# A change to a kernel

A Trainium2 kernel in raw Bass. Each change is traced through the code before it is run; then its result is given, and at the end why.

## The inputs

From the reference program:

~~~python
kernel_name = 'mk_lm_tower_d1_tok_ids512_r4_e4caa2'
~~~

The reference program's inputs, by name, type and shape:

~~~text
x: int32 [8, 256]
L0_tok_pos_table: float32 [512, 128]
L0_tok_nest_table: float32 [16, 128]
L0_tok_seg_table: float32 [8, 128]
L0_tok_W: float32 [384, 128]
L0_attn_W1: float32 [512, 128]
L0_attn_b1: float32 [512]
L0_attn_ln_g: float32 [128]
L0_attn_ln_b: float32 [128]
L0_attn_W2: float32 [128, 128]
L0_attn_b2: float32 [128]
L0_ffn_expert_weights: float32 [1024, 2]
L0_ffn_expert_indices: int32 [1024, 2]
L0_ffn_w1: float32 [8, 128, 512]
L0_ffn_w2: float32 [8, 512, 128]
~~~

## The kernel

This version passes the check below. Parts that the changes do not touch are left out, as marked.

~~~python
import concourse.bass as bass
from concourse import mybir
from contextlib import ExitStack
F32, BF16, I32 = mybir.dt.float32, mybir.dt.bfloat16, mybir.dt.int32
ALU = mybir.AluOpType
ACT = mybir.ActivationFunctionType
P = 128
B, S, D = 8, 256, 128
CH = S // P
NC = B * CH
H, HD = 8, 16
NEST, SEG = 16, 8
PIECES = ((0, 0), (0, 1), (1, 0), (0, 2), (1, 1), (2, 0))
KS = HD * len(PIECES)
SC = S + P
HALVES = ((0, 2, 4, 6), (1, 3, 5, 7))
E, FF = 8, 512
# ... lines 18 to 25 stand in the diff
    with ctx:
        def sb(name, shape, dt=F32):
            return ctx.enter_context(nc.sbuf_tensor(name, shape, dt))
        def pb(name):
            return ctx.enter_context(nc.psum_tensor(name, [P, 512], F32))
        def sem(name):
            return ctx.enter_context(nc.semaphore(name))
        ident = sb("ident", [P, P])
        ids = sb("ids", [B, S], I32)
# ... lines 35 to 38 left out
        W1_sb = sb("W1_sb", [P, 4, D])
        W2_sb = sb("W2_sb", [P, D])
        rows6 = sb("rows6", [6, P])
        cols6 = sb("cols6", [P, 6])
        b1_cols, g_col, b_col = cols6[:, 0:4], cols6[:, 4:5], cols6[:, 5:6]
        W1T = sb("W1T", [P, 4, P])
        W2T = sb("W2T", [P, D])
        posT = sb("posT", [P, CH, P])
        tabT = sb("tabT", [P, 2, P])
        PW = sb("PW", [P, CH, D])
        raw = sb("raw", [P, 3, D])
# ... lines 50 to 52 left out
        ones_bf = sb("ones_bf", [P, P], BF16)
        cmpf = sb("cmpf", [B, 7, S])
        delta = sb("delta", [B, S])
        depth = sb("depth", [B, S])
        lowest = sb("lowest", [B, S])
        nestf = sb("nestf", [B, S])
        segf = sb("segf", [B, S])
        segi = sb("segi", [B, S], I32)
        segi8 = sb("segi8", [B, S], I32)
        zeroB = sb("zeroB", [B, S])
# ... lines 63 to 70 left out
        h_all = sb("h_all", [P, NC, D])
# ... lines 72 to 75 left out
        mhalf = sb("mhalf", [P, MC])
# ... lines 77 to 79 left out
        qkp = [sb(f"qkp{i}", [P, 2, 2, S], BF16) for i in range(3)]
        qkr = sb("qkr", [P, 2, 2, S])
        stacks = sb("stacks", [KS, R, 2, H, S], BF16)
# ... lines 83 to 89 stand in the diff
        ve2 = sb("ve2", [P, CH])
        rs2 = sb("rs2", [P, CH])
# ... lines 92 to 120 stand in the diff
        block = ctx.enter_context(nc.Block())
        @block.sync
        def _(sp):
# ... lines 124 to 139 left out
            def stack(b):
                q = b % 2
                if b >= 2:
                    sp.wait_ge(stk[(b - 2) % R], 16 * NDMA * ((b - 2) // R + 1))
                for piece in range(3):
                    sp.wait_ge(s[("p1_s", "p2_s", "p3_s")[piece]], b + 1)
                    sp.dma_start(bounce[q, piece], qkp[piece][:, q, :, :]).then_inc(bounced[piece], 16)
                if b >= R:
                    sp.wait_ge(s["scores_ps"], 4 * (b - R + 1))
                for piece in range(3):
                    sp.wait_ge(bounced[piece], 16 * (b + 1))
                    for slot, pair in enumerate(PIECES):
                        for side in range(2):
                            if pair[side] == piece:
                                sp.dma_start(stacks[HD * slot:HD * (slot + 1), b % R, side, :, :],
                                             bounce[q, piece, :, side, :].rearrange("(h r) s -> r h s", r=HD)).then_inc(stk[b % R], 16)
# ... lines 156 to 177 stand in the diff
            g.iota(rowi[:, :], pattern=[[0, 1]], base=0, channel_multiplier=1).then_inc(s["rows"], 1)
            pool.wait_ge(s["sel0"], 1)
            v = sel[:, :, :, :].rearrange("k t b (q r) -> k t b q r", r=32)
            for t in range(2):
                for r in range(3):
                    g.memset(v[:, t, :, r, 16 * t:16 * t + (NEST, SEG)[t]], 1.0).then_inc(s["sel0"], 1)
            pool.wait_ge(s["sel0"], 7)
            for t in range(2):
# ... lines 186 to 191 stand in the diff
                g.tensor_tensor(rs1[:, q, :], ve1[:, q, :], mhalf[:, 0:CH], ALU.pow).then_inc(s["rs1_s"], 1)
# ... lines 193 to 199 stand in the diff
                pool.wait_ge(s["ve2_s"], b + 1)
                g.tensor_tensor(rs2[:, :], ve2[:, :], mhalf[:, 0:CH], ALU.pow).then_inc(s["rs2_s"], 1)
            def gated(b):
# ... lines 203 to 231 stand in the diff
                q = b % 2
                act.wait_ge(s["qk_ps"], b + 1)
                if b >= 2:
# ... lines 235 to 238 left out
            def gate_v(b):
# ... lines 240 to 245 left out
                src = PROJ[:, S:2 * S].rearrange("p (c j e r) -> p c j e r", c=CH, e=2, r=HD)
                for e in range(2):
                    a.activation(vpad[:, q, :, e::2, HD * e:HD * e + HD], src[:, :, :, e, :], ACT.Silu).then_inc(s["v_ready"], 1)
# ... lines 249 to 259 stand in the diff
                if b:
                    act.wait_ge(s["o_ps"], b)
                a.activation(oT[:, :], OTB[:, 0:S], ACT.Copy).then_inc(s["ot_ready"], 1)
            def affine(b):
                act.wait_ge(s["xot_ps"], b + 1)
                if b:
                    act.wait_ge(s["z_ready"], b)
                a.activation(xa[:, :], OUTC[:, S:2 * S], ACT.Identity, scale=g_col, bias=b_col).then_inc(s["xa_ready"], 1)
# ... lines 268 to 298 stand in the diff
            v.memset(mhalf[:, :], -0.5).then_inc(s["consts"], 1)
# ... lines 300 to 320 stand in the diff
            dve.wait_ge(s["dep"], 1)
            v.tensor_tensor_scan(lowest[:, :], depth[:, :], zeroB[:, :], 0.0, ALU.min, ALU.min).then_inc(s["low"], 1)
            dve.wait_ge(s["low"], 1)
            v.tensor_tensor(nestf[:, :], depth[:, :], lowest[:, :], ALU.subtract).then_inc(s["nst"], 1)
            dve.wait_ge(s["nst"], 1)
            v.tensor_scalar(code[:, 0, :], nestf[:, :], 0.0, float(NEST - 1), ALU.max, ALU.min).then_inc(s["code_ready"], 1)
            dve.wait_ge(s["sgi"], 3)
            v.tensor_copy(code[:, 1, :], segi8[:, :]).then_inc(s["code_ready"], 1)
            dve.wait_ge(s["rows"], 1)
            v.tensor_scalar(row32[:, :], rowi[:, :], 31, None, ALU.bitwise_and).then_inc(s["idx_ready"], 1)
            dve.wait_ge(s["idx_ready"], 1)
            v.tensor_copy(rowf[:, :], row32[:, :]).then_inc(s["idx_ready"], 1)
            dve.wait_ge(s["idx_ready"], 2)
# ... lines 334 to 352 stand in the diff
            dve.wait_ge(s["pc1"], 1)
            v.tensor_tensor(rest[:, :, :], raw[:, :, :], rhs_pieces[:, :, :], ALU.subtract).then_inc(s["pc2"], 1)
            dve.wait_ge(s["pc2"], 1)
            v.tensor_copy(rhs_pieces[32:64, :, :], rest[32:64, :, :])
            v.tensor_copy(piece2[64:96, :, :], rest[64:96, :, :]).then_inc(s["pc3"], 1)
            dve.wait_ge(s["pc3"], 1)
# ... lines 359 to 368 stand in the diff
                dve.wait_ge(s["embed_ps"], b + 1)
                v.tensor_tensor(hb, XB[:, 0:S].rearrange("p (c n) -> p c n", c=CH), PW[:, :, :], ALU.add).then_inc(s["h_ready"], 1)
                dve.wait_ge(s["h_ready"], b + 1)
# ... lines 372 to 377 left out
                v.tensor_scalar(ve1[:, q, :], mv1[:, q, :, 1], EPS, None, ALU.add).then_inc(s["ve1_s"], 1)
# ... lines 379 to 390 left out
                v.tensor_copy(xT[:, b % 2, :], XB[:, S:2 * S]).then_inc(s["xt_ready"], 1)
# ... lines 392 to 404 left out
            def stats2(b):
                dve.wait_ge(s["o_ps"], b + 1)
                for c in range(CH):
                    v.bn_stats(bst2[:, c, :], OUTC[:, P * c:P * c + P]).then_inc(s["st2"], 1)
                for c in range(CH):
                    dve.wait_ge(s["st2"], CH * b + c + 1)
                    v.bn_aggr(mv2[:, c, :], bst2[:, c, :]).then_inc(s["mv2_s"], 1)
                dve.wait_ge(s["mv2_s"], CH * (b + 1))
                v.tensor_scalar(ve2[:, :], mv2[:, :, 1], EPS, None, ALU.add).then_inc(s["ve2_s"], 1)
            def normalise2(b):
                dve.wait_ge(s["rs2_s"], b + 1)
                if b:
                    dve.wait_ge(s["xot_ps"], b)
                for c in range(CH):
                    v.tensor_scalar(xo[:, c, :], OUTC[:, P * c:P * c + P], mv2[:, c, 0:1], rs2[:, c:c + 1],
                                    ALU.subtract, ALU.mult).then_inc(s["xo_ready"], 1)
            def residual(b):
# ... lines 422 to 428 stand in the diff
            split(0)
            normalise(1)
# ... lines 431 to 483 stand in the diff
            tr = nc.tensor.transpose
            pe.wait_ge(s["ident_ready"], 1)
            pe.wait_ge(s["small_in"], 48)
            pe.wait_ge(s["pos_in"], 16)
            tr(XB[:, 0:NEST], nest_sb[:, :], ident[0:NEST, 0:NEST])
            tr(XB[:, 16:16 + SEG], seg_sb[:, :], ident[0:SEG, 0:SEG])
            pe.wait_ge(s["cols_in"], 48)
            tr(XB[:, 24:30], rows6[:, :], ident[0:6, 0:6])
# ... lines 492 to 506 stand in the diff
                for b in (2 * n, 2 * n + 1):
                    dst = bank[SCORE[n]][:, S * (b % 2):S * (b % 2) + S]
                    mm(dst, sel[:, 0, b, :], code[:, 0, :], start=True, stop=False)
                    last = mm(dst, sel[:, 1, b, :], code[:, 1, :], start=False, stop=True)
                last.then_inc(s["code_ps"], 1)
            def embed(b):
# ... lines 513 to 518 left out
                for c in range(CH):
                    last = mm(XB[:, P * c:P * c + P], onehot[:, b, P * c:P * c + P], rhs_pieces[:, 0, :], start=True, stop=True)
                last.then_inc(s["embed_ps"], 1)
            def transpose_x(b):
                pe.wait_ge(s["xn_ready"], CH * (b + 1))
                pe.wait_ge(s["h_ready"], b + 1)
                for c in range(CH):
                    last = tr(XB[:, S + P * c:S + P * c + P], xn[:, b % 2, c, :], ident[:, :])
# ... lines 527 to 536 left out
            def project_gv(b):
                pe.wait_ge(s["qk_ready"], 2 * (b + 1))
                mm(PROJ[:, 0:S], W1T[:, 0, :], xT[:, b % 2, :], start=True, stop=True)
                for c in range(CH):
                    dst = PROJ[:, S + P * c:S + P * c + P]
                    mm(dst, xT[:, b % 2, P * c:P * c + P], W1T[:, 3, :], start=True, stop=False)
                    last = mm(dst, ones_bf[:, :], rhs_pieces[:, 1, :], start=False, stop=True)
                last.then_inc(s["gv_ps"], 1)
            def scores(b, n):
                G, q = 4 * b + n, b % R
# ... lines 547 to 551 left out
                for k, h in enumerate(HALVES[n // 2][2 * (n % 2):2 * (n % 2) + 2]):
                    dst, kk, qq = bank[SCORE[i + k]], stacks[:, q, 1, h, :], stacks[:, q, 0, h, :]
                    mm(dst[:, P:SC], kk[:, 0:P], qq, start=True, stop=True)
                    last = mm(dst[:, 0:P], kk[:, P:S], qq[:, P:S], start=True, stop=True)
                last.then_inc(s["scores_ps"], 1)
            def attend(b, half):
                q = b % R
                pe.wait_ge(s["masked"], 4 * b + 2 * half + 2)
                if half == 0:
                    pe.wait_ge(s["v_ready"], 2 * (b + 1))
                    if b:
# ... lines 563 to 569 stand in the diff
                last.then_inc(s["av_done"], 1)
            def transpose_o(b):
                pe.wait_ge(s["ot_ready"], b + 1)
                if b:
                    pe.wait_ge(s["h2_ready"], b)
                for c in range(CH):
                    last = tr(OUTC[:, P * c:P * c + P], oT[:, P * c:P * c + P], ident[:, :])
                last.then_inc(s["o_ps"], 1)
            def transpose_xo(b):
                pe.wait_ge(s["xo_ready"], CH * (b + 1))
                for c in range(CH):
                    last = tr(OUTC[:, S + P * c:S + P * c + P], xo[:, c, :], ident[:, :])
                last.then_inc(s["xot_ps"], 1)
            def out_proj(b):
                pe.wait_ge(s["z_ready"], b + 1)
                for c in range(CH):
                    dst = OUTC[:, P * c:P * c + P]
                    mm(dst, z[:, P * c:P * c + P], W2T[:, :], start=True, stop=False)
# ... lines 588 to 594 stand in the diff
            project_qk(0)
            project_gv(0)
            transpose_x(1)
            embed(2)
# ... lines 599 to 663 stand in the diff
def kernel(**inputs):
    import numpy as np
# ... lines 666 to 678 left out
~~~

## The check

Each version is built for the chip and then run in the instruction-level simulator with its race detector on. The run must end, and the outputs must be finite and agree with the reference within bounds. A version can fail by a data race, a semaphore race, a deadlock, NaN or inf, wrong values, a read of memory that it has not written, or a refusal by the build. The simulator fills memory that was never written with NaN and refuses most reads of bytes that still belong to an earlier tile.

## Change 1, to the kernel above

~~~diff
--- before.py
+++ after.py
@@ -18,8 +18,13 @@
 FC = FF // P
 TM = 1024
 MC = TM // P
-TT = 512
+TOPK = 2
+NA = TM * TOPK
+NB = (NA + E * (P - 1)) // P
+ROW = D + 2
+NOBODY = 1 << 20
 EPS = 1e-5
+PR = 8
 R = 4
 def build(nc, x, pos_table, nest_table, seg_table, tok_W, W1, b1, ln_g, ln_b, W2, b2, route_w, route_e, w1, w2, out):
     ctx = ExitStack()
@@ -83,7 +88,7 @@
         bounce = nc.dram_tensor("bounce", (2, 3, P, 2, S), BF16, kind="Internal").ap()
         gate = sb("gate", [P, R, S])
         vpad = sb("vpad", [P, R, CH, H, 32])
-        probs = sb("probs", [P, 4, 2, SC])
+        probs = sb("probs", [P, PR, 2, SC])
         oT = sb("oT", [P, S])
         bst2 = sb("bst2", [P, CH, 6])
         mv2 = sb("mv2", [P, CH, 2])
@@ -92,29 +97,60 @@
         xo = sb("xo", [P, CH, D])
         xa = sb("xa", [P, S])
         z = sb("z", [P, S])
-        w1_sb = sb("w1_sb", [P, E, FF])
-        w2_sb = sb("w2_sb", [P, E, FC, D])
-        re_i = sb("re_i", [P, MC, 2], I32)
-        re_f = sb("re_f", [P, MC, 2])
-        rw = sb("rw", [P, MC, 2])
-        coef = sb("coef", [P, 2, E, MC])
-        coefs = sb("coefs", [P, E, MC])
+        upper = sb("upper", [P, P], BF16)
+        re_i = sb("re_i", [P, MC, TOPK], I32)
+        re_f = sb("re_f", [P, MC * TOPK])
+        rw = sb("rw", [P, MC, TOPK])
+        chosen = sb("chosen", [P, E, MC * TOPK])
+        restart = sb("restart", [P, E, MC * TOPK])
+        rank = sb("rank", [P, E, MC * TOPK])
+        count_bf = sb("count_bf", [P, E], BF16)
+        zeros8 = sb("zeros8", [P, E])
+        prefix = sb("prefix", [P, 2, E])
+        full_i = sb("full_i", [P, E], I32)
+        blocks_i = sb("blocks_i", [P, E], I32)
+        blocks = sb("blocks", [P, E])
+        ends = sb("ends", [P, E])
+        starts = sb("starts", [P, E])
+        offset = sb("offset", [P, E])
+        place = sb("place", [P, E, MC * TOPK])
+        placed = sb("placed", [P, E, MC * TOPK])
+        slot_f = sb("slot_f", [P, MC * TOPK])
+        slot = sb("slot", [P, MC * TOPK], I32)
+        block_no = sb("block_no", [P, NB, E])
+        passed = sb("passed", [P, NB, E])
+        owner_f = sb("owner_f", [P, NB])
+        owner7 = sb("owner7", [P, NB])
+        owner = sb("owner", [P, NB], I32)
         bst3 = sb("bst3", [P, MC, 6])
         mv3 = sb("mv3", [P, MC, 2])
         ve3 = sb("ve3", [P, MC])
         rs3 = sb("rs3", [P, MC])
-        xm = sb("xm", [P, MC, D])
-        xmT = sb("xmT", [P, TM])
-        hid = sb("hid", [P, 2, FC, TT])
+        xrow = sb("xrow", [P, MC, TOPK, ROW])
+        xb = sb("xb", [P, NB, ROW])
+        xbT = sb("xbT", [P, NB * P])
+        w1s = [sb(f"w1s{i}", [P, FF]) for i in range(2)]
+        w2_sb = sb("w2_sb", [P, E * FC * D])
+        hid = [sb(f"hid{i}", [P, FF]) for i in range(2)]
+        yw = [sb(f"yw{i}", [P, D]) for i in range(2)]
+        spent = probs[:, :, :, :].rearrange("p g a n -> p (g a n)")
+        yb = spent[:, 0:NA // P * D].rearrange("p (c k d) -> p c k d", k=TOPK, d=D)
+        ysum = spent[:, NA // P * D:NA // P * D + MC * D].rearrange("p (c d) -> p c d", d=D)
+        slots_dram = nc.dram_tensor("slots_dram", (NB * P, ROW), F32, kind="Internal").ap()
+        y_dram = nc.dram_tensor("y_dram", (NA, D), F32, kind="Internal").ap()
         bank = [pb(f"bank{i}") for i in range(8)]
         SCORE, PROJ, OUTC, OTB, XB = (0, 1, 2, 3), bank[4], bank[5], bank[6], bank[7]
-        names = """ids_in small_in cols_in attnw_in bias_in pos_in rts_in w1_in w2_in ident0 ident_ready sel0 sel_ready
-        consts rows idx_ready cmp del dep low nst sgi sgf code_ready tab0 tr_ps tabs_ready w1t_ps w1t_ready pw_ps pw_ready nw_ps raw0 raw_ready
-        pc1 pc2 pc3 pc4 pieces_ready code_ps onehot_ready embed_ps h_ready st1 mv1_s ve1_s rs1_s xn_ready xt_ps xt_ready
+        names = """ids_in small_in cols_in attnw_in bias_in pos_in rts_in w2_in ident0 ident_ready sel0 sel_ready upper0 upper_ready
+        consts rows idx_ready o_cnt c_cnt del dep low nst sgi sgf code_ready tab0 tr_ps tabs_ready w1t_ps w1t_ready pw_ps pw_ready raw0 raw_ready
+        pc1 pc2 pc3 pieces_ready code_ps onehot_ready embed_ps h_ready st1 mv1_s ve1_s rs1_s xn_ready xt_ps xt_ready
         qk_ps qk_ready gv_ps g_ready v_ready p1_s r1_s p2_s p3_s scores_ps probs_ready masked av_done ot_ready o_ps st2 mv2_s ve2_s rs2_s
-        xo_ready xot_ps xa_ready z_ready y_ps h2_ready stored vz cf0 cf1 coef_ready st3 mv3_s ve3_s rs3_s xm_ready xmt_ps xmt_ready
-        hid_ps hid_ready ye_ps acc_ready"""
+        xo_ready xot_ps xa_ready z_ready y_ps h2_ready stored vz
+        e_f chosen_s restart_s ranked counted prefix_ps prefix_ready rnd blocks_s slots_ready owner_ready
+        xb0 slots_cleared rows_meta st3 mv3_s ve3_s rs3_s xm_ready scattered xb_in xbt_ps xbt_ready
+        hid_ps hid_ready ye_ps yw_ready y_stored yb_in ysum_ready out_ready"""
         s = {n: sem(n) for n in names.split()}
+        w1_in = [sem("w1_in_even"), sem("w1_in_odd")]
+        y_out = [sem("y_out_even"), sem("y_out_odd")]
         stk = [sem(f"stacks_in{i}") for i in range(R)]
         bounced = [sem(f"bounced{i}") for i in range(3)]
         NDMA = 2 * len(PIECES)
@@ -156,22 +192,48 @@
             def store(b):
                 sp.wait_ge(s["h2_ready"], b + 1)
                 sp.dma_start(out[b].rearrange("(c p) d -> p c d", p=P), h_all[:, CH * b:CH * b + CH, :]).then_inc(s["stored"], 16)
+            sp.wait_ge(s["xb0"], 2)
+            sp.dma_start(slots_dram.rearrange("(i p) n -> p i n", p=P), xb[:, :, :]).then_inc(s["slots_cleared"], 16)
             stack(0)
-            sp.dma_start(w1_sb[:, :, :], w1.rearrange("e p f -> p e f")).then_inc(s["w1_in"], 16)
-            sp.dma_start(w2_sb[:, :, :, :].rearrange("p e c d -> p (e c) d"), w2.rearrange("e (c p) d -> p (e c) d", p=P)).then_inc(s["w2_in"], 16)
-            for b in range(1, B):
+            stack(1)
+            sp.dma_start(w2_sb[:, :].rearrange("p (g d) -> p g d", d=D), w2.rearrange("e (c p) d -> p (e c) d", p=P)).then_inc(s["w2_in"], 16)
+            for b in range(2, B):
                 stack(b)
             for b in range(TM // S, B):
                 store(b)
-            for c in range(MC):
-                sp.wait_ge(s["acc_ready"], (E - 1) * MC + c + 1)
-                sp.dma_start(out[c // CH, P * (c % CH):P * (c % CH) + P, :], h_all[:, c, :]).then_inc(s["stored"], 16)
-            sp.wait_ge(s["stored"], 16 * (B - TM // S + MC))
+            def stage(i, q, first):
+                if not first:
+                    sp.wait_ge(s["hid_ps"], i - 1)
+                e = sp.value_load(owner[0:1, bass.ds(i, 1)], min_val=0, max_val=E - 1)
+                sp.dma_start(w1s[q][:, :], w1[bass.ds(e, 1)].rearrange("a p f -> (a p) f")).then_inc(w1_in[q], 16)
+            sp.wait_ge(s["owner_ready"], 1)
+            stage(0, 0, True)
+            stage(1, 1, True)
+            sp.wait_ge(s["scattered"], 16 * MC * TOPK)
+            for n in range(0, NB, 4):
+                m = min(4, NB - n)
+                sp.dma_start(xb[:, n:n + m, :], slots_dram[P * n:P * (n + m), :].rearrange("(i p) n -> p i n", p=P)).then_inc(s["xb_in"], 16)
+                sp.wait_ge(s["xb_in"], 16 * (n // 4 + 1))
+            with sp.Fori(2, NB - 2, 2) as i:
+                stage(i, 0, False)
+                stage(i + 1, 1, False)
+            if NB % 2:
+                stage(NB - 1, (NB - 1) % 2, False)
+            for q in range(2):
+                sp.wait_ge(y_out[q], 16 * ((NB + 1 - q) // 2))
+            for n in range(0, MC, 2):
+                sp.dma_start(yb[:, n:n + 2, :, :], y_dram[TOPK * P * n:TOPK * P * (n + 2), :].rearrange("(c p k) d -> p c k d", p=P, k=TOPK)).then_inc(s["yb_in"], 16)
+                sp.wait_ge(s["yb_in"], 16 * (n // 2 + 1))
+            for n in range(0, MC, 2):
+                sp.wait_ge(s["out_ready"], n // 2 + 1)
+                sp.dma_start(out[n // 2].rearrange("(c p) d -> p c d", p=P), ysum[:, n:n + 2, :]).then_inc(s["stored"], 16)
+            sp.wait_ge(s["stored"], 16 * B)
         @block.gpsimd
         def _(pool):
             g = nc.gpsimd
             g.memset(ident[:, :], 0.0).then_inc(s["ident0"], 1)
             g.memset(sel[:, :, :, :], 0.0).then_inc(s["sel0"], 1)
+            g.memset(upper[:, :], 1.0).then_inc(s["upper0"], 1)
             pool.wait_ge(s["ident0"], 1)
             g.affine_select(out=ident[:, :], in_=ident[:, :], compare_op=ALU.not_equal, fill=1.0, base=0,
                             pattern=[[-1, P]], channel_multiplier=1).then_inc(s["ident_ready"], 1)
@@ -186,6 +248,16 @@
                 g.affine_select(out=sel[:, t, :, :], in_=sel[:, t, :, :], compare_op=ALU.is_equal, fill=0.0, base=0,
                                 pattern=[[1, B], [0, P]], channel_multiplier=-1).then_inc(s["sel_ready"], 1)
             g.memset(vpad[:, :, :, :, :], 0.0).then_inc(s["vz"], 1)
+            pool.wait_ge(s["upper0"], 1)
+            g.affine_select(out=upper[:, :], in_=upper[:, :], compare_op=ALU.is_gt, fill=0.0, base=0,
+                            pattern=[[1, P]], channel_multiplier=-1).then_inc(s["upper_ready"], 1)
+            g.memset(xb[:, :, :], 0.0).then_inc(s["xb0"], 1)
+            pool.wait_ge(s["xb0"], 1)
+            g.memset(xb[:, :, D:D + 1].bitcast(I32), NOBODY).then_inc(s["xb0"], 1)
+            g.iota(block_no[:, :, :], pattern=[[1, NB], [0, E]], base=0, channel_multiplier=0, allow_small_or_imprecise_dtypes=True).then_inc(s["rows"], 1)
+            g.iota(xrow[:, :, :, D:D + 1].bitcast(I32), pattern=[[TOPK * P, MC], [1, TOPK], [0, 1]], base=0, channel_multiplier=TOPK).then_inc(s["rows_meta"], 1)
+            pool.wait_ge(s["rts_in"], 32)
+            g.tensor_copy(xrow[:, :, :, D + 1:D + 2], rw[:, :, :]).then_inc(s["rows_meta"], 1)
             def rstd1(b):
                 q = b % 2
                 pool.wait_ge(s["ve1_s"], b + 1)
@@ -193,7 +265,7 @@
             def mask(b, n):
                 G = 4 * b + n
                 pool.wait_ge(s["probs_ready"], G + 1)
-                a = probs[:, G % 4, :, 0:2 * P]
+                a = probs[:, G % PR, :, 0:2 * P]
                 g.affine_select(out=a, in_=a, compare_op=ALU.is_ge, fill=0.0, base=0,
                                 pattern=[[0, 2], [0, 2], [1, P]], channel_multiplier=-1).then_inc(s["masked"], 1)
             def rstd2(b):
@@ -203,29 +275,67 @@
                 pool.wait_ge(s["xa_ready"], b + 1)
                 if b:
                     pool.wait_ge(s["y_ps"], b)
-                g.tensor_tensor(z[:, :], xa[:, :], gate[:, b % 4, :], ALU.mult).then_inc(s["z_ready"], 1)
+                g.tensor_tensor(z[:, :], xa[:, :], gate[:, b % R, :], ALU.mult).then_inc(s["z_ready"], 1)
+            def rstd3(b):
+                pool.wait_ge(s["ve3_s"], b + 1)
+                g.tensor_tensor(rs3[:, CH * b:CH * b + CH], ve3[:, CH * b:CH * b + CH], mhalf[:, 0:CH], ALU.pow).then_inc(s["rs3_s"], 1)
+            def scatter(n):
+                c, k = n // TOPK, n % TOPK
+                pool.wait_ge(s["xm_ready"], c + 1)
+                if n == 0:
+                    pool.wait_ge(s["slots_ready"], 1)
+                    pool.wait_ge(s["slots_cleared"], 16)
+                    pool.wait_ge(s["rows_meta"], 2)
+                g.indirect_dma_start(slots_dram, bass.IndirectOffsetOnAxis(ap=slot[:, n:n + 1].bitcast(mybir.dt.uint32), axis=0),
+                                     xrow[:, c, k, :], None).then_inc(s["scattered"], 16)
             pool.wait_ge(s["consts"], 1)
             for b in range(3):
                 rstd1(b)
-            for b in range(B + 1):
+            sent = 0
+            for b in range(B + 2):
+                if b >= 2:
+                    gated(b - 2)
                 if b < B:
                     mask(b, 0)
-                if b >= 1:
+                    mask(b, 1)
+                if 1 <= b <= B:
                     rstd2(b - 1)
                 if b < B:
-                    mask(b, 1)
                     mask(b, 2)
-                if b >= 1:
-                    gated(b - 1)
                 if b + 3 < B:
                     rstd1(b + 3)
+                if 2 <= b < 2 + TM // S:
+                    rstd3(b - 2)
                 if b < B:
                     mask(b, 3)
-            pool.wait_ge(s["ve3_s"], 1)
-            g.tensor_tensor(rs3[:, :], ve3[:, :], mhalf[:, :], ALU.pow).then_inc(s["rs3_s"], 1)
+                while sent < min(2 * TOPK * max(b - 2, 0), MC * TOPK, 3 * max(b - 2, 0)):
+                    scatter(sent)
+                    sent += 1
+            assert sent == MC * TOPK
+            def scatter_y(i, q):
+                pool.wait_ge(s["yw_ready"], i + 1)
+                number = xb[:, i, D:D + 1]
+                g.indirect_dma_start(y_dram, bass.IndirectOffsetOnAxis(ap=number.bitcast(mybir.dt.uint32), axis=0),
+                                     yw[q][:, :], None, bounds_check=NA - 1, oob_is_err=False).then_inc(y_out[q], 16)
+            for i in range(NB):
+                scatter_y(i, i % 2)
         @block.scalar
         def _(act):
             a = nc.scalar
+            a.preload_act_table(ACT.Silu)
+            act.wait_ge(s["tr_ps"], 1)
+            act.wait_ge(s["tab0"], 1)
+            for r in range(3):
+                a.activation(tabT[:, 0, 32 * r:32 * r + NEST], XB[:, 0:NEST], ACT.Copy)
+                a.activation(tabT[:, 1, 32 * r + 16:32 * r + 16 + SEG], XB[:, 16:16 + SEG], ACT.Copy)
+            a.activation(cols6[:, :], XB[:, 24:30], ACT.Copy)
+            a.activation(posT[:, :, :], XB[:, 256:512].rearrange("p (c n) -> p c n", c=CH), ACT.Copy).then_inc(s["tabs_ready"], 1)
+            act.wait_ge(s["pw_ps"], 1)
+            a.activation(raw[:, 0, :], XB[:, 256:256 + D], ACT.Copy).then_inc(s["raw_ready"], 1)
+            a.activation(PW[:, :, :], XB[:, 0:256].rearrange("p (c n) -> p c n", c=CH), ACT.Copy).then_inc(s["pw_ready"], 1)
+            act.wait_ge(s["w1t_ps"], 1)
+            a.activation(W1T[:, :, :], PROJ[:, :].rearrange("p (k n) -> p k n", k=4), ACT.Copy).then_inc(s["w1t_ready"], 1)
+            a.activation(W2T[:, :], OUTC[:, 0:D], ACT.Copy).then_inc(s["w1t_ready"], 1)
             act.wait_ge(s["tabs_ready"], 1)
             act.wait_ge(s["vz"], 1)
             def project(b):
@@ -249,11 +359,11 @@
             def silu(b, n):
                 G = 4 * b + n
                 act.wait_ge(s["scores_ps"], G + 1)
-                if G >= 4:
-                    act.wait_ge(s["av_done"], G // 2 - 1)
+                if G >= PR:
+                    act.wait_ge(s["av_done"], (G - PR) // 2 + 1)
                 i = 2 * (G % 2)
                 for k in range(2):
-                    last = a.activation(probs[:, G % 4, k, :], bank[SCORE[i + k]][:, 0:SC], ACT.Silu, scale=HD ** -0.5)
+                    last = a.activation(probs[:, G % PR, k, :], bank[SCORE[i + k]][:, 0:SC], ACT.Silu, scale=HD ** -0.5)
                 last.then_inc(s["probs_ready"], 1)
             def evac_o(b):
                 act.wait_ge(s["av_done"], 2 * b + 2)
@@ -268,31 +378,34 @@
             for b in range(2):
                 project(b)
                 gate_v(b)
-            for b in range(B + 1):
-                if b >= 1:
-                    evac_o(b - 1)
+            for b in range(B + 2):
+                if b >= 2:
+                    affine(b - 2)
                 if b < B:
                     silu(b, 0)
                     silu(b, 1)
                 if b + 2 < B:
                     project(b + 2)
+                if 1 <= b <= B:
+                    evac_o(b - 1)
                 if b < B:
                     silu(b, 2)
-                if b >= 1:
-                    affine(b - 1)
                 if b + 2 < B:
                     gate_v(b + 2)
                 if b < B:
                     silu(b, 3)
-            u = 0
-            for e in range(E):
-                for t in range(TM // TT):
-                    act.wait_ge(s["hid_ps"], FC * (u + 1))
-                    if u >= 2:
-                        act.wait_ge(s["ye_ps"], (TT // P) * (u - 1))
-                    for f in range(FC):
-                        a.activation(hid[:, u % 2, f, :], bank[f][:, :], ACT.Gelu).then_inc(s["hid_ready"], 1)
-                    u += 1
+            def gelu(i, q, first):
+                act.wait_ge(s["hid_ps"], i + 1)
+                if not first:
+                    act.wait_ge(s["ye_ps"], i - 1)
+                a.activation(hid[q][:, :], bank[q][:, :], ACT.Gelu).then_inc(s["hid_ready"], 1)
+            gelu(0, 0, True)
+            gelu(1, 1, True)
+            with act.Fori(2, NB - 2, 2) as i:
+                gelu(i, 0, False)
+                gelu(i + 1, 1, False)
+            if NB % 2:
+                gelu(NB - 1, (NB - 1) % 2, False)
         @block.vector
         def _(dve):
             v = nc.vector
@@ -300,21 +413,29 @@
             v.memset(tabT[:, :, :], 0.0).then_inc(s["tab0"], 1)
             v.memset(raw[:, 1:3, :], 0.0).then_inc(s["raw0"], 1)
             v.memset(ones_bf[:, :], 1.0)
+            v.memset(zeros8[:, :], 0.0)
             v.memset(zeroB[:, :], 0.0).then_inc(s["consts"], 1)
             dve.wait_ge(s["ids_in"], 16)
-            for n, c in enumerate((40, 123, 91, 41, 125, 93)):
-                v.tensor_scalar(cmpf[:, n, :], ids[:, :], float(c), None, ALU.is_equal)
-            v.tensor_scalar(cmpf[:, 6, :], ids[:, :], 39990.0, None, ALU.is_gt).then_inc(s["cmp"], 1)
-            dve.wait_ge(s["cmp"], 1)
-            v.tensor_reduce(delta[:, :], cmpf[:, 0:3, :].rearrange("p n s -> p s n"), mybir.AxisListType.X, ALU.add).then_inc(s["del"], 1)
-            v.tensor_reduce(nestf[:, :], cmpf[:, 3:6, :].rearrange("p n s -> p s n"), mybir.AxisListType.X, ALU.add).then_inc(s["del"], 1)
-            dve.wait_ge(s["consts"], 2)
-            v.tensor_tensor_scan(segf[:, :], cmpf[:, 6, :], zeroB[:, :], 0.0, ALU.add, ALU.add).then_inc(s["sgi"], 1)
-            dve.wait_ge(s["del"], 2)
-            v.tensor_tensor(delta[:, :], delta[:, :], nestf[:, :], ALU.subtract).then_inc(s["del"], 1)
+            opens, closes = (40, 91, 123), (41, 93, 125)
+            v.tensor_scalar(cmpf[:, 6, :], ids[:, :], 39990.0, None, ALU.is_gt).then_inc(s["sgf"], 1)
+            for n in range(3):
+                for sign, codes, done in ((0, opens, "o_cnt"), (3, closes, "c_cnt")):
+                    if n == 0:
+                        v.tensor_scalar(cmpf[:, sign, :], ids[:, :], float(codes[0]), None, ALU.is_equal).then_inc(s[done], 1)
+                    else:
+                        dve.wait_ge(s[done], n)
+                        v.scalar_tensor_tensor(cmpf[:, sign + n, :], ids[:, :], float(codes[n]), cmpf[:, sign + n - 1, :],
+                                               ALU.is_equal, ALU.add).then_inc(s[done], 1)
+                if n == 0:
+                    dve.wait_ge(s["consts"], 2)
+                    dve.wait_ge(s["sgf"], 1)
+                    v.tensor_tensor_scan(segf[:, :], cmpf[:, 6, :], zeroB[:, :], 0.0, ALU.add, ALU.add).then_inc(s["sgi"], 1)
+            dve.wait_ge(s["o_cnt"], 3)
+            dve.wait_ge(s["c_cnt"], 3)
+            v.tensor_tensor(delta[:, :], cmpf[:, 2, :], cmpf[:, 5, :], ALU.subtract).then_inc(s["del"], 1)
             dve.wait_ge(s["sgi"], 1)
             v.tensor_copy(segi[:, :], segf[:, :]).then_inc(s["sgi"], 1)
-            dve.wait_ge(s["del"], 3)
+            dve.wait_ge(s["del"], 1)
             v.tensor_tensor_scan(depth[:, :], delta[:, :], zeroB[:, :], 0.0, ALU.add, ALU.add).then_inc(s["dep"], 1)
             dve.wait_ge(s["sgi"], 2)
             v.tensor_scalar(segi8[:, :], segi[:, :], 7, None, ALU.bitwise_and).then_inc(s["sgi"], 1)
@@ -334,19 +455,6 @@
             v.tensor_scalar(rowge[:, :], rowf[:, :], 16.0, -16.0, ALU.is_ge, ALU.mult).then_inc(s["idx_ready"], 1)
             dve.wait_ge(s["idx_ready"], 3)
             v.tensor_tensor(rowcode[:, :], rowf[:, :], rowge[:, :], ALU.add).then_inc(s["idx_ready"], 1)
-            dve.wait_ge(s["tr_ps"], 1)
-            dve.wait_ge(s["tab0"], 1)
-            for r in range(3):
-                v.tensor_copy(tabT[:, 0, 32 * r:32 * r + NEST], XB[:, 0:NEST])
-                v.tensor_copy(tabT[:, 1, 32 * r + 16:32 * r + 16 + SEG], XB[:, 16:16 + SEG])
-            v.tensor_copy(cols6[:, :], XB[:, 24:30])
-            v.tensor_copy(posT[:, :, :], XB[:, 256:512].rearrange("p (c n) -> p c n", c=CH)).then_inc(s["tabs_ready"], 1)
-            dve.wait_ge(s["w1t_ps"], 1)
-            v.tensor_copy(W1T[:, :, :], PROJ[:, :].rearrange("p (k n) -> p k n", k=4)).then_inc(s["w1t_ready"], 1)
-            v.tensor_copy(W2T[:, :], OUTC[:, 0:D]).then_inc(s["w1t_ready"], 1)
-            dve.wait_ge(s["pw_ps"], 1)
-            v.tensor_copy(PW[:, :, :], XB[:, 0:256].rearrange("p (c n) -> p c n", c=CH)).then_inc(s["pw_ready"], 1)
-            v.tensor_copy(raw[:, 0, :], XB[:, 256:256 + D]).then_inc(s["raw_ready"], 1)
             dve.wait_ge(s["raw_ready"], 1)
             dve.wait_ge(s["bias_in"], 96)
             v.tensor_copy(rhs_pieces[:, :, :], raw[:, :, :]).then_inc(s["pc1"], 1)
@@ -359,10 +467,12 @@
             v.tensor_tensor(rhs_pieces[64:96, :, :], rest[64:96, :, :], piece2[64:96, :, :], ALU.subtract)
             v.memset(rhs_pieces[96:128, :, :], 0.0).then_inc(s["pieces_ready"], 1)
             dve.wait_ge(s["idx_ready"], 4)
-            for n in range(B // 2):
+            def spread(n):
                 dve.wait_ge(s["code_ps"], n + 1)
                 v.tensor_scalar(onehot[:, 2 * n:2 * n + 2, :], bank[SCORE[n]][:, :].rearrange("p (b s) -> p b s", b=2),
                                 rowcode[:, 0:1], None, ALU.is_equal).then_inc(s["onehot_ready"], 1)
+            spread(0)
+            dve.wait_ge(s["pw_ready"], 1)
             def embed(b):
                 q = b % 2
                 hb = h_all[:, CH * b:CH * b + CH, :]
@@ -422,7 +532,65 @@
                 hb = h_all[:, CH * b:CH * b + CH, :]
                 dve.wait_ge(s["y_ps"], b + 1)
                 v.tensor_tensor(hb, OUTC[:, 0:S].rearrange("p (c n) -> p c n", c=CH), hb, ALU.add).then_inc(s["h2_ready"], 1)
+            def stats3(b):
+                dve.wait_ge(s["h2_ready"], b + 1)
+                for c in range(CH * b, CH * b + CH):
+                    v.bn_stats(bst3[:, c, :], h_all[:, c, :]).then_inc(s["st3"], 1)
+                for c in range(CH * b, CH * b + CH):
+                    dve.wait_ge(s["st3"], c + 1)
+                    v.bn_aggr(mv3[:, c, :], bst3[:, c, :]).then_inc(s["mv3_s"], 1)
+                dve.wait_ge(s["mv3_s"], CH * (b + 1))
+                v.tensor_scalar(ve3[:, CH * b:CH * b + CH], mv3[:, CH * b:CH * b + CH, 1], EPS, None, ALU.add).then_inc(s["ve3_s"], 1)
+            def normalise3(b):
+                dve.wait_ge(s["rs3_s"], b + 1)
+                for c in range(CH * b, CH * b + CH):
+                    for k in range(TOPK):
+                        last = v.tensor_scalar(xrow[:, c, k, 0:D], h_all[:, c, :], mv3[:, c, 0:1], rs3[:, c:c + 1],
+                                               ALU.subtract, ALU.mult)
+                    last.then_inc(s["xm_ready"], 1)
+            def route():
+                NJ = MC * TOPK
+                dve.wait_ge(s["rts_in"], 32)
+                v.tensor_copy(re_f[:, :], re_i[:, :, :].rearrange("p c k -> p (c k)")).then_inc(s["e_f"], 1)
+                v.memset(restart[:, :, :], 1.0).then_inc(s["restart_s"], 1)
+                dve.wait_ge(s["e_f"], 1)
+                for e in range(E):
+                    last = v.tensor_scalar(chosen[:, e, :], re_f[:, :], float(e), None, ALU.is_equal)
+                last.then_inc(s["chosen_s"], 1)
+                dve.wait_ge(s["restart_s"], 1)
+                v.memset(restart[:, :, 0:1], 0.0).then_inc(s["restart_s"], 1)
+                dve.wait_ge(s["restart_s"], 2)
+                dve.wait_ge(s["chosen_s"], 1)
+                v.tensor_tensor_scan(rank[:, :, :].rearrange("p e j -> p (e j)"), restart[:, :, :].rearrange("p e j -> p (e j)"),
+                                     chosen[:, :, :].rearrange("p e j -> p (e j)"), 0.0, ALU.mult, ALU.add).then_inc(s["ranked"], 1)
+                dve.wait_ge(s["ranked"], 1)
+                v.tensor_copy(count_bf[:, :], rank[:, :, NJ - 1]).then_inc(s["counted"], 1)
+                dve.wait_ge(s["prefix_ps"], 1)
+                v.tensor_copy(prefix[:, :, :], bank[3][:, 0:2 * E].rearrange("p (a e) -> p a e", a=2)).then_inc(s["prefix_ready"], 1)
+                dve.wait_ge(s["prefix_ready"], 1)
+                steps = 0
+                def then(ins):
+                    nonlocal steps
+                    steps += 1
+                    ins.then_inc(s["rnd"], 1)
+                    dve.wait_ge(s["rnd"], steps)
+                then(v.tensor_scalar(full_i[:, :], prefix[:, 1, :], float(P - 1), None, ALU.add))
+                then(v.tensor_scalar(blocks_i[:, :], full_i[:, :], P.bit_length() - 1, None, ALU.arith_shift_right))
+                then(v.tensor_copy(blocks[:, :], blocks_i[:, :]))
+                then(v.tensor_tensor_scan(ends[:, :], blocks[:, :], zeros8[:, :], 0.0, ALU.add, ALU.add))
+                then(v.tensor_tensor(starts[:, :], ends[:, :], blocks[:, :], ALU.subtract))
+                then(v.scalar_tensor_tensor(offset[:, :], starts[:, :], float(P), prefix[:, 0, :], ALU.mult, ALU.add))
+                then(v.tensor_tensor(place[:, :, :], rank[:, :, :], offset[:, :].unsqueeze(2).to_broadcast([P, E, NJ]), ALU.add))
+                then(v.tensor_tensor(placed[:, :, :], place[:, :, :], chosen[:, :, :], ALU.mult))
+                then(v.tensor_reduce(slot_f[:, :], placed[:, :, :].rearrange("p e j -> p j e"), mybir.AxisListType.X, ALU.add))
+                v.tensor_scalar(slot[:, :], slot_f[:, :], -1.0, None, ALU.add).then_inc(s["slots_ready"], 1)
+                dve.wait_ge(s["rows"], 2)
+                then(v.tensor_tensor(passed[:, :, :], block_no[:, :, :], ends[:, :].unsqueeze(1).to_broadcast([P, NB, E]), ALU.is_ge))
+                then(v.tensor_reduce(owner_f[:, :], passed[:, :, :], mybir.AxisListType.X, ALU.add))
+                v.tensor_scalar(owner[:, :], owner_f[:, :], float(E - 1), None, ALU.min).then_inc(s["owner_ready"], 1)
             embed(0)
+            for n in range(1, B // 2):
+                spread(n)
             normalise(0)
             evac_x(0)
             embed(1)
@@ -431,53 +599,46 @@
             evac_x(1)
             embed(2)
             split(1)
-            for b in range(B + 1):
+            route()
+            for b in range(B + 2):
                 if b + 2 < B:
                     normalise(b + 2)
                     evac_x(b + 2)
-                if b >= 1:
-                    stats2(b - 1)
+                if b >= 2:
+                    residual(b - 2)
+                if 2 <= b < 2 + TM // S:
+                    stats3(b - 2)
                 if b + 2 < B:
                     split(b + 2)
-                if b >= 1:
-                    normalise2(b - 1)
+                if 1 <= b <= B:
+                    stats2(b - 1)
                 if b + 3 < B:
                     embed(b + 3)
-                if b >= 1:
-                    residual(b - 1)
-            dve.wait_ge(s["rts_in"], 32)
-            v.tensor_copy(re_f[:, :, :], re_i[:, :, :]).then_inc(s["cf0"], 1)
-            dve.wait_ge(s["cf0"], 1)
-            for e in range(E):
-                for k in range(2):
-                    v.scalar_tensor_tensor(coef[:, k, e, :], re_f[:, :, k], float(e), rw[:, :, k], ALU.is_equal, ALU.mult).then_inc(s["cf1"], 1)
-            dve.wait_ge(s["cf1"], 2 * E)
-            v.tensor_tensor(coefs[:, :, :], coef[:, 0, :, :], coef[:, 1, :, :], ALU.add).then_inc(s["coef_ready"], 1)
-            dve.wait_ge(s["h2_ready"], TM // S)
-            for c in range(MC):
-                v.bn_stats(bst3[:, c, :], h_all[:, c, :]).then_inc(s["st3"], 1)
-            for c in range(MC):
-                dve.wait_ge(s["st3"], c + 1)
-                v.bn_aggr(mv3[:, c, :], bst3[:, c, :]).then_inc(s["mv3_s"], 1)
-            dve.wait_ge(s["mv3_s"], MC)
-            v.tensor_scalar(ve3[:, :], mv3[:, :, 1], EPS, None, ALU.add).then_inc(s["ve3_s"], 1)
-            dve.wait_ge(s["rs3_s"], 1)
-            for c in range(MC):
-                v.tensor_scalar(xm[:, c, :], h_all[:, c, :], mv3[:, c, 0:1], rs3[:, c:c + 1],
-                                ALU.subtract, ALU.mult).then_inc(s["xm_ready"], 1)
-            for n in range(2):
-                dve.wait_ge(s["xmt_ps"], n + 1)
-                v.tensor_copy(xmT[:, TT * n:TT * n + TT], bank[4 + n][:, :]).then_inc(s["xmt_ready"], 1)
-            dve.wait_ge(s["coef_ready"], 1)
-            n = 0
-            for e in range(E):
-                for c in range(MC):
-                    dve.wait_ge(s["ye_ps"], n + 1)
-                    if e:
-                        dve.wait_ge(s["acc_ready"], n + 1 - MC)
-                    v.scalar_tensor_tensor(h_all[:, c, :], bank[4 + n % 4][:, 0:D], coefs[:, e, c:c + 1], h_all[:, c, :],
-                                           ALU.mult, ALU.add).then_inc(s["acc_ready"], 1)
-                    n += 1
+                if 2 <= b < 2 + TM // S:
+                    normalise3(b - 2)
+                if 1 <= b <= B:
+                    normalise2(b - 1)
+            for n in range(0, NB, 4):
+                m = min(4, NB - n)
+                dve.wait_ge(s["xbt_ps"], n // 4 + 1)
+                v.tensor_copy(xbT[:, P * n:P * (n + m)], bank[4 + (n // 4) % 2][:, 0:P * m]).then_inc(s["xbt_ready"], 1)
+            def weigh(i, q, first):
+                dve.wait_ge(s["ye_ps"], i + 1)
+                if not first:
+                    dve.wait_ge(y_out[q], (i - q) * 8)
+                v.tensor_scalar(yw[q][:, :], bank[6 + q][:, 0:D], xb[:, bass.ds(i, 1), D + 1], None, ALU.mult).then_inc(s["yw_ready"], 1)
+            weigh(0, 0, True)
+            weigh(1, 1, True)
+            with dve.Fori(2, NB - 2, 2) as i:
+                weigh(i, 0, False)
+                weigh(i + 1, 1, False)
+            weigh(NB - 1, 0, False)
+            for n in range(0, MC, 2):
+                dve.wait_ge(s["yb_in"], 16 * (n // 2 + 1))
+                v.tensor_tensor(ysum[:, n:n + 2, :], yb[:, n:n + 2, 0, :], yb[:, n:n + 2, 1, :], ALU.add).then_inc(s["ysum_ready"], 1)
+            for n in range(0, MC, 2):
+                dve.wait_ge(s["ysum_ready"], n // 2 + 1)
+                v.tensor_tensor(ysum[:, n:n + 2, :], ysum[:, n:n + 2, :], h_all[:, n:n + 2, :], ALU.add).then_inc(s["out_ready"], 1)
         @block.tensor
         def _(pe):
             mm = nc.tensor.matmul
@@ -492,15 +653,15 @@
             for c in range(CH):
                 last = tr(XB[:, 256 + P * c:256 + P * c + P], pos_sb[:, c, :], ident[:, :])
             last.then_inc(s["tr_ps"], 1)
-            pe.wait_ge(s["attnw_in"], 32)
-            for k in range(4):
-                tr(PROJ[:, P * k:P * k + P], W1_sb[:, k, :], ident[:, :])
-            tr(OUTC[:, 0:D], W2_sb[:, :], ident[:, :]).then_inc(s["w1t_ps"], 1)
             pe.wait_ge(s["tabs_ready"], 1)
             for c in range(CH):
                 mm(XB[:, P * c:P * c + P], posT[:, c, :], tokW_sb[:, 0, :], start=True, stop=True)
             mm(XB[:, 256:256 + D], tabT[:, 0, :], tokW_sb[:, 1, :], start=True, stop=False)
             mm(XB[:, 256:256 + D], tabT[:, 1, :], tokW_sb[:, 2, :], start=False, stop=True).then_inc(s["pw_ps"], 1)
+            pe.wait_ge(s["attnw_in"], 32)
+            for k in range(4):
+                tr(PROJ[:, P * k:P * k + P], W1_sb[:, k, :], ident[:, :])
+            tr(OUTC[:, 0:D], W2_sb[:, :], ident[:, :]).then_inc(s["w1t_ps"], 1)
             pe.wait_ge(s["code_ready"], 2)
             pe.wait_ge(s["sel_ready"], 2)
             for n in range(B // 2):
@@ -563,7 +724,7 @@
                         pe.wait_ge(s["ot_ready"], b)
                 for c in range(CH):
                     for j, h in enumerate(HALVES[half]):
-                        pr = probs[:, (2 * half + j // 2) % 4, j % 2, :]
+                        pr = probs[:, (4 * b + 2 * half + j // 2) % PR, j % 2, :]
                         dst = OTB[32 * j:32 * j + 32, P * c:S]
                         last = mm(dst, vpad[:, q, c, h, :], pr[:, P:SC] if c == 0 else pr[:, 0:P],
                                   start=(half == 0 and c == 0), stop=(half == 1 and c == 1), skip_group_check=True)
@@ -588,7 +749,6 @@
                     last = mm(dst, ones_bf[:, :], rhs_pieces[:, 2, :], start=False, stop=True)
                 last.then_inc(s["y_ps"], 1)
             pe.wait_ge(s["pw_ready"], 1)
-            pe.wait_ge(s["raw_ready"], 1)
             embed(0)
             transpose_x(0)
             embed(1)
@@ -599,65 +759,78 @@
             project_qk(1)
             project_gv(1)
             pe.wait_ge(s["onehot_ready"], 4)
-            for b in range(B + 1):
+            pe.wait_ge(s["upper_ready"], 1)
+            pe.wait_ge(s["counted"], 1)
+            mm(bank[3][:, 0:E], upper[:, :], count_bf[:, :], start=True, stop=True)
+            mm(bank[3][:, E:2 * E], ones_bf[:, :], count_bf[:, :], start=True, stop=True).then_inc(s["prefix_ps"], 1)
+            for b in range(B + 2):
                 if b < B:
                     scores(b, 0)
+                    if b == 0:
+                        pe.wait_ge(s["prefix_ready"], 1)
                     scores(b, 1)
                 if b + 2 < B:
                     transpose_x(b + 2)
                     project_qk(b + 2)
-                if b >= 1:
-                    transpose_o(b - 1)
+                if 1 <= b <= B:
+                    attend(b - 1, 1)
+                if b >= 2:
+                    out_proj(b - 2)
                 if b < B:
                     scores(b, 2)
-                    attend(b, 0)
                 if b + 2 < B:
                     project_gv(b + 2)
-                if b >= 1:
-                    transpose_xo(b - 1)
+                if 1 <= b <= B:
+                    transpose_o(b - 1)
                 if b < B:
                     scores(b, 3)
                 if b + 3 < B:
                     embed(b + 3)
-                if b >= 1:
-                    out_proj(b - 1)
-                if b < B:
-                    attend(b, 1)
-            pe.wait_ge(s["h2_ready"], B)
-            for n in range(2):
-                for c in range(4):
-                    pe.wait_ge(s["xm_ready"], 4 * n + c + 1)
-                    last = tr(bank[4 + n][:, P * c:P * c + P], xm[:, 4 * n + c, :], ident[:, :])
-                last.then_inc(s["xmt_ps"], 1)
-            pe.wait_ge(s["w1_in"], 16)
+                if b < B:
+                    attend(b, 0)
+                if 1 <= b <= B:
+                    transpose_xo(b - 1)
+            for n in range(0, NB, 4):
+                m = min(4, NB - n)
+                pe.wait_ge(s["xb_in"], 16 * (n // 4 + 1))
+                if n >= 8:
+                    pe.wait_ge(s["xbt_ready"], n // 4 - 1)
+                else:
+                    pe.wait_ge(s["h2_ready"], B)
+                for i in range(m):
+                    last = tr(bank[4 + (n // 4) % 2][:, P * i:P * i + P], xb[:, n + i, 0:D], ident[:, :])
+                last.then_inc(s["xbt_ps"], 1)
             pe.wait_ge(s["w2_in"], 16)
-            units = [(e, t) for e in range(E) for t in range(TM // TT)]
-            def up(u):
-                e, t = units[u]
-                if e == 0:
-                    pe.wait_ge(s["xmt_ready"], t + 1)
+            pe.wait_ge(s["owner_ready"], 1)
+            pe.wait_ge(s["xbt_ready"], (NB + 3) // 4)
+            def up(i, q, first):
+                pe.wait_ge(w1_in[q], 16 * (i // 2 + 1) if isinstance(i, int) else (i + 2 - q) * 8)
+                if not first:
+                    pe.wait_ge(s["hid_ready"], i - 1)
                 for f in range(FC):
-                    if u:
-                        pe.wait_ge(s["hid_ready"], FC * (u - 1) + f + 1)
-                    mm(bank[f][:, :], w1_sb[:, e, P * f:P * f + P], xmT[:, TT * t:TT * t + TT], start=True, stop=True).then_inc(s["hid_ps"], 1)
-            def down(u):
-                e, t = units[u]
-                pe.wait_ge(s["hid_ready"], FC * (u + 1))
-                if u == 0:
-                    pe.wait_ge(s["xmt_ready"], 2)
-                for c in range(TT // P):
-                    n = 4 * u + c
-                    if n >= 4:
-                        pe.wait_ge(s["acc_ready"], n - 3)
-                    for f in range(FC):
-                        last = mm(bank[4 + n % 4][:, 0:D], hid[:, u % 2, f, P * c:P * c + P], w2_sb[:, e, f, :],
-                                  start=(f == 0), stop=(f == FC - 1))
-                    last.then_inc(s["ye_ps"], 1)
-            up(0)
-            for u in range(len(units)):
-                if u + 1 < len(units):
-                    up(u + 1)
-                down(u)
+                    last = mm(bank[q][:, P * f:P * f + P], w1s[q][:, P * f:P * f + P], xbT[:, bass.ds(i * P, P)], start=True, stop=True)
+                last.then_inc(s["hid_ps"], 1)
+            def down(i, q, first):
+                pe.wait_ge(s["hid_ready"], i + 1)
+                if not first:
+                    pe.wait_ge(s["yw_ready"], i - 1)
+                e = pe.value_load(owner[0:1, bass.ds(i, 1)], min_val=0, max_val=E - 1)
+                for f in range(FC):
+                    last = mm(bank[6 + q][:, 0:D], hid[q][:, P * f:P * f + P], w2_sb[:, bass.ds(e * (FC * D) + f * D, D)],
+                              start=(f == 0), stop=(f == FC - 1))
+                last.then_inc(s["ye_ps"], 1)
+            up(0, 0, True)
+            up(1, 1, True)
+            down(0, 0, True)
+            up(2, 0, False)
+            down(1, 1, True)
+            with pe.Fori(2, NB - 2, 2) as i:
+                up(i + 1, 1, False)
+                down(i, 0, False)
+                up(i + 2, 0, False)
+                down(i + 1, 1, False)
+            assert NB % 2
+            down(NB - 1, 0, False)
 _INS = ["x", "L0_tok_pos_table", "L0_tok_nest_table", "L0_tok_seg_table", "L0_tok_W", "L0_attn_W1", "L0_attn_b1",
         "L0_attn_ln_g", "L0_attn_ln_b", "L0_attn_W2", "L0_attn_b2", "L0_ffn_expert_weights", "L0_ffn_expert_indices",
         "L0_ffn_w1", "L0_ffn_w2"]
~~~

### Trace

1. Inventory.
- Constants: TOPK=2, NA=2048, NB=(2048+1016)//128=23, ROW=130, NOBODY=2^20, PR=8 (probs becomes 8 deep).
- Buffers: routing tables, `xrow`, `xb`, `xbT`, `w1s`, `hid`, `yw`, and `yb`/`ysum` as views of probs; DRAM `slots_dram` and `y_dram`; new semaphores.
- SP: clear DMA, expert weight staging, block loads, final stores.
- Pool: `upper`, `xb`, iotas, gated two trips late, rstd3, two scatters.
- ACT: startup evacuations, reordered loop, gelu loop.
- DVE: bracket counts, `spread`, `route`, stats3/normalise3, weigh, final sums.
- PE: moved W1 transposes, prefix matmuls in bank 3, new loop order, up/down.

2. Space. Probs +12288, xb 11960, xbT 11776, xrow 8320, w1s 4096, hid 4096 and yw 1024 stand against removed w1_sb 16384, xm and xmT 8192, old hid 16384. Growth is about 12.6 KB plus a few KB of tables. The full total cannot be formed; of the printed tiles, stacks 32768, probs 24576 and w2_sb 16384 alone stay below 208 KiB. The views need 2048+1024=3072 of probs' 6144 columns.

3. Startup on ACT. It waits `tr_ps` 1 and `tab0` 1, then writes tabT, cols6, posT; `tabs_ready` is on the last. PE then overwrites XB. The removed PE wait on `raw_ready` is a suspicion: could embed overwrite XB while raw is read? ACT copies raw first and PW second, and `pw_ready` is on the second in a FIFO queue, so `pe.wait_ge(s["pw_ready"], 1)` covers both. DVE reads PW after its own added `pw_ready` wait. W1T's readers wait in lines 527 to 536, which are not printed.

4. Bracket counts. `o_cnt` goes 1, 2, 3, with waits 1 and 2 before each chained read, and 3 before delta. `c_cnt` is the same. The sets {40,91,123} and {41,93,125} are unchanged. The segment scan waits `sgf` and `consts` 2. zeros8 precedes zeroB's increment.

5. spread. Only spread(0) precedes embed(0) on DVE, so PE's embed(0) must need one `onehot_ready`. That wait is in unseen lines; the separate `pe.wait_ge(s["onehot_ready"], 4)` later indicates the earlier ones are smaller. Banks 0 to 3 are reused only after that 4.

6. route. upper[p,j]=1 for j>p, so bank 3 columns 0:8 hold exclusive prefixes and 8:16 totals. Both matmuls use start in disjoint columns and nothing accumulates later. The copy to prefix waits `prefix_ps`; scores(0,1), the first writer of bank 3, waits `prefix_ready`. The scan restarts where `restart` is 0. Slot = rank + 128*start + prefix - 1, unique. Blocks = (n+127)>>7, at most 23 in sum. Each dependent step waits through `then`; the last, slot and owner, carry their own semaphores. block_no waits `rows` 2. PE reaches the prefix matmuls after project_gv(1), which needs nothing DVE does after split(1), so no cycle.

7. Main loop, trip b=4. PE: scores(4,0..1), transpose_x(6), project_qk(6), attend(3,1), out_proj(2), scores(4,2), project_gv(6), transpose_o(3), scores(4,3), embed(7), attend(4,0), transpose_xo(3). out_proj(2) needs gated(2), first on Pool, which needs affine(2), first on ACT, which needs transpose_xo(2) from trip 3. transpose_o(3) waits `h2_ready` 3 from residual(2), which follows normalise(6) and evac_x(6) on DVE and needs out_proj(2), already issued. stats2(3) then gets `o_ps`. rstd3(2) needs stats3(2), ahead of normalise3 on DVE. No cycle. Trips 8 and 9 drain items 6 and 7.

8. Probs ring. silu at G=8 waits `av_done` 1 (attend(0,0), G 0 and 1); G=10 waits 2. PE reads (4b+2half+j//2)%8, the same slots. OTB: attend(4,0) waits `ot_ready` 4, and nothing else writes OTB between halves.

9. Gate ring. gate_v(b+2) overwrites the slot gated(b-2) reads. The old order had affine(b-1) waiting `z_ready` b-1; now affine(b-2) waits only b-2. Is the reuse closed? It depends on lines 240 to 245, left out. If they wait `z_ready` b-1, gated(b-2) is first in Pool's trip and no cycle forms. It stays a risk, not a finding.

10. OUTC as one bank. ACT's affine read ends before out_proj via `z_ready`; DVE's reads end before transpose_xo via `xo_ready` and before transpose_o via `h2_ready`. These sides do not overlap.

11. Scatter. `xb` is zeroed, the number column set after `xb0` 1, and SP stores after 2. Pool waits `slots_cleared` 16 and `rows_meta` 2. Trip 3 sends n=0..2 (c up to 1, normalise3(0) done in trip 2); trip 4 up to n=5 (c=2); trip 8 reaches 16. SP waits 256, a full total, before reloading xb. Row number 256c+2p+k matches `(c p k)`. NOBODY exceeds NA-1 and is dropped; every one of 2048 rows is written. The slots are distinct, so unordered scatters do not overlap.

12. The copy `xrow[:, :, :, D + 1:D + 2]` from `rw[:, :, :]` has shape [P,8,2,1] against [P,8,2]. Counts agree; whether the builder minds the trailing 1 is not something the Trainium skill says.

13. FFN. Trips i=2,4,..,20 cover 2..21, with 22 after. PE: the last trip does up(21), down(20), up(22), down(21), then down(22). up: `w1_in[q]` (i+2-q)*8 gives 32 at i=2 and 3, 192 at 22 (twelfth load). stage(i) waits `hid_ps` i-1, so up(i-2) is done. up waits `hid_ready` i-1; gelu waits `ye_ps` i-1; down waits `yw_ready` i-1. weigh waits `y_out[q]` (i-q)*8: 16 at 2 and 3, 176 at 22, eleven scatters. Only one scatter per semaphore is in flight, which matters because the Trainium skill's DMA page warns that two in-flight DMAs sharing a semaphore can meet an intermediate threshold early. Final waits are 192 and 176.

14. Transposes into banks 4 and 5 wait `h2_ready` 8, then `xbt_ready` n//4-1 (n=8 waits 1). up(0) takes bank 0 after attend's `masked`, which implies silu has read it. Bank 6 was evacuated before transpose_o(7); bank 7 was read before later DVE increments that PE waits on.

15. Ending. yb loads follow `y_out`, which follows every probs reader. The sum waits `yb_in`, the residual add `ysum_ready`, the store `out_ready`. `stored`: 4+4 DMAs give 128=16*B.

16. Weighing. No printed line yields a failure. The riskiest new access is `yw[q]` rewritten under its scatter, closed by `dve.wait_ge(y_out[q], (i - q) * 8)`. Remaining doubt lies in the unseen gate wait and builder acceptance of shapes and register operands. A pass is expected.

Verdict before the run: it passes the check (chance of passing: 77 in 100).

### Result

The version passed the check.

## Why change 1 passed

A near version failed with a data race:

~~~text
PsumBankConflict: PSUM bank conflict (core 0): PE WRITE(bank7) and the earlier Activation READ(bank7) both use PSUM bank 7, partitions 0-31, and nothing orders them: the earlier instruction is Activation instruction #8 and engine PE is only synchronized with Activation instructions through #7.
Prior Instruction I-714 : ACT Activation out=[dt.float32@cols6_set:[[6, 128], [1, 6]]] in=[dt.float32@bank7_set+24:[[512, 128], [1, 6]], 0, 1, 0] func=ActivationFunctionType.Copy  update:S[tabs_ready]++1
[cut]
~~~

From that version to this one:

~~~diff
--- before.py
+++ after.py
@@ -329,6 +329,6 @@
                 a.activation(tabT[:, 0, 32 * r:32 * r + NEST], XB[:, 0:NEST], ACT.Copy)
                 a.activation(tabT[:, 1, 32 * r + 16:32 * r + 16 + SEG], XB[:, 16:16 + SEG], ACT.Copy)
+            a.activation(cols6[:, :], XB[:, 24:30], ACT.Copy)
             a.activation(posT[:, :, :], XB[:, 256:512].rearrange("p (c n) -> p c n", c=CH), ACT.Copy).then_inc(s["tabs_ready"], 1)
-            a.activation(cols6[:, :], XB[:, 24:30], ACT.Copy).then_inc(s["tabs_ready"], 1)
             act.wait_ge(s["pw_ps"], 1)
             a.activation(raw[:, 0, :], XB[:, 256:256 + D], ACT.Copy).then_inc(s["raw_ready"], 1)
@@ -337,5 +337,5 @@
             a.activation(W1T[:, :, :], PROJ[:, :].rearrange("p (k n) -> p k n", k=4), ACT.Copy).then_inc(s["w1t_ready"], 1)
             a.activation(W2T[:, :], OUTC[:, 0:D], ACT.Copy).then_inc(s["w1t_ready"], 1)
-            act.wait_ge(s["tabs_ready"], 2)
+            act.wait_ge(s["tabs_ready"], 1)
             act.wait_ge(s["vz"], 1)
             def project(b):
@@ -654,8 +654,4 @@
                 last = tr(XB[:, 256 + P * c:256 + P * c + P], pos_sb[:, c, :], ident[:, :])
             last.then_inc(s["tr_ps"], 1)
-            pe.wait_ge(s["attnw_in"], 32)
-            for k in range(4):
-                tr(PROJ[:, P * k:P * k + P], W1_sb[:, k, :], ident[:, :])
-            tr(OUTC[:, 0:D], W2_sb[:, :], ident[:, :]).then_inc(s["w1t_ps"], 1)
             pe.wait_ge(s["tabs_ready"], 1)
             for c in range(CH):
@@ -663,4 +659,8 @@
             mm(XB[:, 256:256 + D], tabT[:, 0, :], tokW_sb[:, 1, :], start=True, stop=False)
             mm(XB[:, 256:256 + D], tabT[:, 1, :], tokW_sb[:, 2, :], start=False, stop=True).then_inc(s["pw_ps"], 1)
+            pe.wait_ge(s["attnw_in"], 32)
+            for k in range(4):
+                tr(PROJ[:, P * k:P * k + P], W1_sb[:, k, :], ident[:, :])
+            tr(OUTC[:, 0:D], W2_sb[:, :], ident[:, :]).then_inc(s["w1t_ps"], 1)
             pe.wait_ge(s["code_ready"], 2)
             pe.wait_ge(s["sel_ready"], 2)
~~~

The easiest place to break is the startup hand-over of bank 7, `XB`. ACT now reads its transposes in eight copies: six into `tabT`, then `cols6`, then `posT`. PE then writes token-table products into the same bank after only `pe.wait_ge(s["tabs_ready"], 1)`. In the passing version the sole `tabs_ready` increment sits on the `posT` copy, which comes last. ACT is a strict FIFO, so that count covers the seven copies before it.

The near version put `posT` seventh, with the first increment, and `a.activation(cols6[:, :], XB[:, 24:30], ACT.Copy)` eighth, with a second one. PE still waited for 1. The message names that pair: the earlier instruction is Activation #8, I-714, reading bank7 into `cols6`, while PE is "only synchronized with Activation instructions through #7".

The W1 transposes also moved behind the products. In neither version do they supply a wait on the `cols6` copy, so the copy order is the repair.

The deciding rule comes from the message. The Trainium skill's PSUM page agrees: two engines in one bank and quadrant at once collide, even at disjoint columns.

On a chip. No chip run of this version is shown, and a pass in the simulator leaves that open.

The trace in hindsight. The forecast was right. Step 3 decided it: it put `tabs_ready` on the last copy before PE overwrites XB, but never asked what happens if `cols6` follows the increment. Step 16 ranked `yw[q]` as riskiest instead.



Recounted and holding: 12600 bytes of listed growth, 23 blocks, waits 32, 192 and 176, and `stored` 128.

Steps 3, 5 and 9 rest partly on left-out lines. Step 9's gate doubt has a nearer answer in print: `project_gv(b + 2)` follows `out_proj(b - 2)` on PE, which waits `z_ready` b-1. `gate_v` likely waits `gv_ps`, but that line is left out. The pass settles, for the checker, step 12's shape doubt and step 16's register operands.

To carry over. When PSUM evacuations move to another engine or are reordered, list every copy that reads the bank. Check that the count the next PE writer waits for is reached only by the last of them.
